# A change to a kernel

A Trainium2 kernel in raw Bass. Each change is traced through the code before it is run; then its result is given, and at the end why.

## The inputs

From the reference program:

~~~python
kernel_name = 'mk_macaron_d2_jaxref_r8_4b9b11'
~~~

The reference program's inputs, by name, type and shape:

~~~text
L0_attn_x: float32 [8, 512, 128]
L0_attn_ln1_g: float32 [128]
L0_attn_ln1_b: float32 [128]
L0_attn_ln2_g: float32 [128]
L0_attn_ln2_b: float32 [128]
L0_attn_Wq: float32 [128, 128]
L0_attn_bq: float32 [128]
L0_attn_Wk: float32 [128, 128]
L0_attn_bk: float32 [128]
L0_attn_Wv: float32 [128, 128]
L0_attn_bv: float32 [128]
L0_attn_Wi: float32 [128, 1]
L0_attn_bi: float32 [1]
L0_attn_Wf: float32 [128, 1]
L0_attn_bf: float32 [1]
L0_attn_Wo: float32 [128, 128]
L0_attn_bo: float32 [128]
L0_attn_W1: float32 [128, 384]
L0_attn_b1: float32 [384]
L0_attn_W2: float32 [384, 128]
L0_attn_b2: float32 [128]
L0_ffn_norm_w: float32 [128]
L0_ffn_w1: float32 [512, 128]
L0_ffn_w3: float32 [512, 128]
L0_ffn_w2: float32 [128, 512]
L0_ffn_gate_w: float32 [8, 128]
L0_ffn_a1: float32 [8, 16, 128]
L0_ffn_b1: float32 [8, 512, 16]
L0_ffn_a3: float32 [8, 16, 128]
L0_ffn_b3: float32 [8, 512, 16]
L0_ffn_a2: float32 [8, 16, 512]
L0_ffn_b2: float32 [8, 128, 16]
L1_attn_Wk: float32 [128, 128]
L1_attn_Wq: float32 [128, 128]
L1_attn_Wv: float32 [128, 128]
L1_attn_Wa: float32 [128, 128]
L1_attn_Wb: float32 [128, 128]
L1_ffn_centroids: float32 [8, 128]
L1_ffn_ln_g: float32 [8, 128]
L1_ffn_ln_b: float32 [8, 128]
L1_ffn_w1: float32 [8, 128, 512]
L1_ffn_b1: float32 [8, 512]
L1_ffn_w2: float32 [8, 512, 128]
L1_ffn_b2: float32 [8, 128]
~~~

## The kernel

This version passes the check below. Parts that the changes do not touch are left out, as marked.

~~~python
from contextlib import ExitStack
import numpy as np
import concourse.bass as bass
from concourse import mybir
F32 = mybir.dt.float32
F32R = mybir.dt.float32r
BF16 = mybir.dt.bfloat16
I32 = mybir.dt.int32
ALU = mybir.AluOpType
ACT = mybir.ActivationFunctionType
AX = mybir.AxisListType.X
P = 128
T = 4
# ... lines 14 to 19 left out
EPS_LN, EPS_RMS, EPS_DEN = 1e-5, 1e-6, 1e-6
# ... lines 21 to 27 left out
A_COL, MEAN_COL, ALPHA_COL, ID_COL, W = P, P + 1, P + 2, P + 3, P + 4
# ... lines 29 to 33 left out
    def __init__(self, sem, k=1):
        self.sem, self.k = sem, k
    def __call__(self, g, n=None):
        return self.sem, max(g * self.k + (self.k if n is None else n), 0)
def lane(n, count):
    return n if 0 <= n < count else None
class Slot:
    def __init__(self, m):
        self.m = m
        self.stat, self.pre, self.main, self.tail = (lane(m + n, MAINS) for n in (2, 1, 0, -1))
        self.a_stat, self.a_pre, self.a_gate, self.a_norm, self.a_up, self.a_down = (lane(m - n, NCH) for n in range(1, 7))
        self.r_stat, self.r_pre, self.r_sort = (lane(m - n, NCH) for n in (9, 10, 11))
SLOTS = [Slot(m) for m in range(-2, MAINS + 3)]
def build(nc, d, out):
    with ExitStack() as ctx:
        def sb(name, shape, dt=F32):
            return ctx.enter_context(nc.sbuf_tensor(name, shape, dt))
        def sem(name, per_item=1):
            return Sem(ctx.enter_context(nc.semaphore(name)), per_item)
        def tok(ap):
            return ap.rearrange("p (t d) -> p t d", t=T)
        def fl(ap):
            return ap.rearrange("p t d -> p (t d)")
        def rows(t):
            return slice(t * P, (t + 1) * P)
        bank = [ctx.enter_context(nc.psum_tensor(f"bank{i}", [P, S], F32)) for i in range(8)]
        x = sb("x", [P, NCH * T, P])
        ident = sb("ident", [P, P]); ident_bf = sb("ident_bf", [P, P], BF16)
        neghalf = sb("neghalf", [P, 2 * T])
        pri = sb("pri", [P, T, E])
        w2 = sb("w2", [P, J, P]); a2 = sb("a2", [P, J, P]); b2 = sb("b2", [P, P])
        gate = sb("gate", [P, E]); normw = sb("normw", [P, 1])
        vecs = sb("vecs", [P, 8]); bif = sb("bif", [P, 2]); half = sb("half", [P, 3]); wif = sb("wif", [P, 2])
        wi_b = sb("wi_b", [P, P]); wf_b = sb("wf_b", [P, P])
        wv = sb("wv", [P, P]); wo = sb("wo", [P, P])
        wm1 = sb("wm1", [P, JM * P]); bm1 = sb("bm1", [P, JM]); wm2 = sb("wm2", [P, JM, P])
        wk_l1 = sb("wk_l1", [P, P]); wq_l1 = sb("wq_l1", [P, P]); wv_l1 = sb("wv_l1", [P, P])
        waT = sb("waT", [P, P]); wbT = sb("wbT", [P, P])
        wak = sb("wak", [P, P]); gmat = sb("gmat", [P, P]); wuT = sb("wuT", [P, P])
# ... lines 73 to 78 stand in the diff
        oh = [sb(f"oh{i}", [P, T, E, R], BF16) for i in range(2)]
        mT = [[sb(f"mT{i}{k}", [P, S]) for k in range(2)] for i in range(2)]
        mdT = sb("mdT", [P, S])
        wT = [[sb(f"wT{i}{k}", [P, S]) for k in range(2)] for i in range(2)]
        ua, ud = [sb(f"ua{k}", [P, S]) for k in range(2)], [sb(f"ud{k}", [P, S]) for k in range(2)]
        sil = [sb(f"sil{i}", [P, S]) for i in range(2)]
        act_ = [[sb(f"act{s}{j}", [P, S]) for j in range(J)] for s in range(2)]
        gsum = [sb(f"gsum{i}", [P, S]) for i in range(2)]
        r1 = sb("r1", [P, S]); r2 = sb("r2", [P, S]); oT = sb("oT", [P, S])
        w1, w3, b1, b3 = act_[0]
        a1, a3 = act_[1][0][:, 0:P], act_[1][0][:, P:2 * P]
        stats_a = sb("stats_a", [P, T, 6]); part_a = sb("part_a", [P, 4, T])
        mv_a = [sb(f"mv_a{i}", [P, T]) for i in range(2)]; sc_a = [sb(f"sc_a{i}", [P, 4, T]) for i in range(2)]
        nb_a = [sb(f"nb_a{i}", [P, 2, T]) for i in range(2)]
        yn_a = sb("yn_a", [P, T, P]); ys = [sb(f"ys{i}", [P, T, P]) for i in range(2)]
        hT = sb("hT", [P, S])
        gi = sb("gi", [P, S]); gf = sb("gf", [P, S]); go = sb("go", [P, S])
        iv = sb("iv", [P, S]); num = sb("num", [P, S]); den = sb("den", [P, S]); oaT = sb("oaT", [P, S])
        denc = sb("denc", [P, 2, T])
        z, h2, h2T = sb("z", [P, T, P]), sb("h2", [P, T, P]), sb("h2T", [P, S])
        msq = [sb(f"msq{j}", [P, S]) for j in range(JM)]; moT = sb("moT", [P, S])
        stats_z = sb("stats_z", [P, T, 6]); part_z = sb("part_z", [P, 4, T])
        mv_z = sb("mv_z", [P, T]); sc_z = sb("sc_z", [P, 2, T]); nb_z = sb("nb_z", [P, T])
        lower = sb("lower", [P, P]); lower_bf = sb("lower_bf", [P, P], BF16); ones_bf = sb("ones_bf", [P, P], BF16); ones = sb("ones", [P, 1])
        token_i = sb("token_i", [P, NCH * T], I32); token = sb("token", [P, NCH * T])
        region = sb("region", [P, E]); one8 = sb("one8", [P, E]); tile_i = sb("tile_i", [P, MORE], I32)
        tile_no = sb("tile_no", [P, MORE]); place_i = sb("place_i", [P, QT], I32); place = sb("place", [P, QT])
        stats_r = sb("stats_r", [P, T, 6]); part_r = sb("part_r", [P, 4, T])
        mv_r = [sb(f"mv_r{i}", [P, T]) for i in range(2)]; sc_r = [sb(f"sc_r{i}", [P, 4, T]) for i in range(2)]
        nb_r = sb("nb_r", [P, T])
        yw4 = sb("yw", [P, 4, T, W]); yw = [yw4[:, i, :, :] for i in range(4)]
        zrow = yw4[:, :, :, :].rearrange("p i t w -> p (i t w)")
        yn4 = [w[:, :, 0:P] for w in yw]
        xnT = sb("xnT", [P, S])
        lg = sb("lg", [P, T, E]); gt = sb("gt", [P, T, E]); pr = sb("pr", [P, T, E]); mx1 = sb("mx1", [P, 2, T])
        oh1 = [sb(f"oh1{i}", [P, T + 1, E], BF16) for i in range(2)]
# ... lines 115 to 124 left out
        beyond = sb("beyond", [P, NT, QT])
        eb1r = sb("eb1r", [E * J, P]); eb1T = sb("eb1T", [P, E, J]); eb2r = sb("eb2r", [E, P]); eb2T = sb("eb2T", [P, E])
        rows_in = nc.dram_tensor("rows_in", [NROWS, W], F32, kind="Internal").ap()
        rows_out = nc.dram_tensor("rows_out", [NCH * S, P], F32, kind="Internal").ap()
        stats_l = sb("stats_l", [P, T, 6]); part_l = sb("part_l", [P, 4, T])
        mv_l = [sb(f"mv_l{i}", [P, T]) for i in range(2)]; sc_l = [sb(f"sc_l{i}", [P, 2, T]) for i in range(2)]
        yn_l = [yn_f, yn_a]
        yT, zT, pr_, pT = [tT, hT], mT[0], act_[0][0:2], act_[0][2:4]
        vu = [z, h2]
        nb_l = sb("nb_l", [P, T]); nmx = sb("nmx", [P, 2]); rs = sb("rs", [P, 2]); rsi = sb("rsi", [P, T])
        with nc.sbuf_tensor("split", [P, 29 * S], F32R) as split:
            def parts(n, width=S):
                return tuple(split[:, (n + k) * S:(n + k) * S + width] for k in range(2))
            w1s, w3s, b1s, b3s = parts(0), parts(2), parts(4), parts(6)
            a1s, a3s = (tuple(split[:, 8 * S + (k + i) * P:8 * S + (k + i + 1) * P] for k in range(2)) for i in (0, 2))
            ts = [parts(9), parts(11)]
            uas = [[parts(13 + 8 * p + 2 * i) for i in range(2)] for p in range(2)]
            uds = [[parts(17 + 8 * p + 2 * i) for i in range(2)] for p in range(2)]
        xin = [sb(f"xin{i}", [P, QT, W]) for i in range(4)]
        xlT = [sb(f"xlT{i}", [P, Q]) for i in range(2)]
        e1 = [sb(f"e1{i}", [P, J * P]) for i in range(3)]; e2 = [sb(f"e2{i}", [P, J, P]) for i in range(3)]
        hT_e = [sb(f"hT_e{i}", [P, J, Q]) for i in range(2)]
        ob = [sb(f"ob{i}", [P, QT, P]) for i in range(4)]; oT_e = [sb(f"oT_e{i}", [P, Q]) for i in range(2)]
        ids = [sb(f"ids{i}", [P, QT], I32) for i in range(4)]; share = [sb(f"share{i}", [P, QT]) for i in range(4)]
        whole = lambda *pairs: [(t[tuple([slice(None)] * len(d[n].shape))], d[n]) for n, t in pairs]
        first_loads = whole(("normw", normw), ("gate", gate))
        ffn_loads = [(a1, d["a1"]), (a3, d["a3"])] + whole(("b1", b1), ("w1", w1), ("b3", b3), ("w3", w3), ("a2", a2), ("w2", w2), ("b2", b2))
        loads = whole(
            ("wif", wif), ("wv", wv), ("wo", wo), ("wm1", wm1),
            ("bm1", bm1), ("wm2", wm2), ("wk_l1", wk_l1), ("wq_l1", wq_l1), ("wv_l1", wv_l1), ("waT", waT), ("wbT", wbT),
            ("cen", cen), ("lng", lng), ("lnb", lnb))
        loads += [(vecs[:, 0:7], d["vecs"]), (bif[:, :], d["bif"].to_broadcast([P, 2])),
                  (eb1r[:, :], d["eb1"].rearrange("o (n p) -> (o n) p", p=P)), (eb2r[:, :], d["eb2"].rearrange("o (n p) -> (o n) p", p=P))]
        first_loaded, ffn_loaded, weights_loaded = sem("first_loaded"), sem("ffn_loaded"), sem("weights_loaded")
        x0_loaded, x_loaded = sem("x0_loaded"), sem("x_loaded")
        zeroed, constants = sem("zeroed"), sem("constants", 4 + E)
# ... lines 161 to 167 stand in the diff
        u_ready, u_masked, u_high, u_low = sem("u_ready", 2), sem("u_masked", 4), sem("u_high", 4), sem("u_low", 4)
        h1_ready, h3_ready, silu_done, act_done, weighted = (
            sem(n, 8) for n in ("h1_ready", "h3_ready", "silu_done", "act_done", "weighted"))
        summed, w2_used, v_ready, r_done, r_ready = sem("summed", 4), sem("w2_used", 4), sem("v_ready", 2), sem("r_done", 2), sem("r_ready")
        out_ready, outT_saved, back_ready, xf_done = sem("out_ready"), sem("outT_saved"), sem("back_ready"), sem("xf_done")
        bn_a, stat_a, rstd_a, normed_a, ynT_a, hT_saved = (
            sem("bn_a", 4), sem("stat_a"), sem("rstd_a", 2), sem("normed_a", 2), sem("ynT_a"), sem("hT_saved"))
        gates_ready, gates_saved, gates_done, scan_steps, oa_ready = sem("gates_ready", 4), sem("gates_saved", 3), sem("gates_done", 3), sem("scan_steps", 3), sem("oa_ready")
        den_ready, den_steps, oab_ready, z_ready, z_added = sem("den_ready"), sem("den_steps", 2), sem("oab_ready"), sem("z_ready"), sem("z_added")
        bn_z, stat_z, rstd_z, normed_z, h2T_ready, h2T_saved = (
            sem("bn_z", 4), sem("stat_z"), sem("rstd_z", 2), sem("normed_z"), sem("h2T_ready"), sem("h2T_saved"))
        m_ready, m_saved, m_leaky, m_squared = sem("m_ready", 3), sem("m_saved", 3), sem("m_leaky", 3), sem("m_squared", 3)
        mo_ready, moT_saved, mback_ready, xa_done = sem("mo_ready"), sem("moT_saved"), sem("mback_ready"), sem("xa_done")
        bn_r, stat_r, rstd_r, inv_steps = sem("bn_r", 4), sem("stat_r"), sem("rstd_r", 2), sem("inv_steps", 2)
        numbered, normed_r, ynT_r, xnT_saved = sem("numbered"), sem("normed_r"), sem("ynT_r"), sem("xnT_saved")
        aff_ready, top1_steps, alpha_arg, alpha_tanh, alpha_ready = (
            sem("aff_ready"), sem("top1_steps", 6), sem("alpha_arg"), sem("alpha_tanh"), sem("alpha_ready"))
        rank_ready, rank_read, row_steps, rows_ready = (
            sem("rank_ready"), sem("rank_read"), sem("row_steps", 3), sem("rows_ready"))
        scattered = [sem(f"scattered{i}", 16 * T) for i in range(4)]
        routing_reset = sem("routing_reset")
        tab_steps, tabs_ready, beyond_steps, beyond_ready = (
            sem("tab_steps", 11), sem("tabs_ready"), sem("beyond_steps", 2), sem("beyond_ready", 2))
        tile_in = [sem(f"tile_in{i}", 16) for i in range(4)]
        wts_in = [sem(f"wts_in{i}", 32) for i in range(3)]
        tile_T, xlT_saved, hid_ready, relu_act, relu_dve, o_ready, ob_ready = (
            sem("tile_T"), sem("xlT_saved"), sem("hid_ready", 2), sem("relu_act", 2), sem("relu_dve", 2), sem("o_ready"), sem("ob_ready"))
        ids_ready, outT_e, oT_e_saved = sem("ids_ready"), sem("outT_e"), sem("oT_e_saved")
        tile_out = [sem(f"tile_out{i}", 16 * QT) for i in range(4)]
        based = sem("based")
        fetched = [sem(f"fetched{i}", 16) for i in range(NCH)]
        bn_l, stat_l, rstd_l, normed_l, ynT_l = (
            sem("bn_l", 4), sem("stat_l"), sem("rstd_l", 2), sem("normed_l"), sem("ynT_l"))
        yT_saved, zT_ready, zT_saved, v1_ready, v1_saved = (
            sem("yT_saved"), sem("zT_ready"), sem("zT_saved"), sem("v1_ready"), sem("v1_saved"))
        sc_ready, nmax_done, exp_done, pT_ready, pT_saved = (
# ... lines 204 to 228 left out
        def xc(c):
            return x[:, (c % NCH) * T:(c % NCH + 1) * T, :]
# ... lines 231 to 235 left out
        def _(sp):
# ... lines 237 to 249 left out
            for call in range(CALLS):
# ... lines 251 to 282 left out
                if call == 0:
                    for c in range(NCH):
                        sp.dma_start(xc(c), rows_out[c * S:(c + 1) * S, :].rearrange("(t p) d -> p t d", p=P)).then_inc(fetched[c].sem, 16)
        @block.tensor
        def _(pe):
# ... lines 288 to 308 left out
            def first_layer(s):
# ... lines 310 to 369 left out
                def pre_T():
                    if q is None:
                        return
                    pe.wait_ge(*normed_f(q))
                    pe.wait_ge(*u_masked(q - 1))
                    transpose4(BPRE, lambda t: yn_f[:, t, :]).then_inc(ynT_f.sem, 1)
# ... lines 376 to 731 left out
            keep_busy(34)
            pe.wait_ge(*scattered[3](NCH // 2 - 1))
            keep_busy(9)
            tiles(1, 4, expert)
        @block.scalar
        def _(act):
            af = nc.scalar.activation
            def products():
                act.wait_ge(prod_ready.sem, 2)
                af(wak[:, :], bank[0][:, 0:P], ACT.Copy).then_inc(prod_saved.sem, 1)
                af(wuT[:, :], bank[1][:, 0:P], ACT.Copy).then_inc(prod_saved.sem, 1)
                act.wait_ge(prod_ready.sem, 3)
                af(eb1T[:, :, :].rearrange("p e j -> p (e j)"), bank[3][:, 0:E * J], ACT.Copy)
                af(eb2T[:, :], bank[3][:, E * J:E * J + E], ACT.Copy).then_inc(prod_saved.sem, 1)
                act.wait_ge(prod_ready.sem, 4)
                af(gmat[:, :], bank[2][:, 0:P], ACT.Copy).then_inc(prod_saved.sem, 1)
            def first_layer(s):
                g, q, l = s.main, s.pre, s.tail
                def silu(k):
                    if g is None:
                        return
                    act.wait_ge(*h1_ready(g, k))
                    act.wait_ge(*act_done(g, k - 2))
                    af(sil[(k - 1) % 2][:, :], bank[BH1[STEPS[k - 1][0] % 2]][:, :], ACT.Silu).then_inc(silu_done.sem, 1)
                def pre_T():
                    if q is None:
                        return
                    act.wait_ge(*ynT_f(q))
                    act.wait_ge(*t_low(q - 1))
                    act.wait_ge(*h3_ready(q - 2))
                    if q == 0:
                        act.wait_ge(first_loaded.sem, 16 * len(first_loads))
                    af(tT[:, :], bank[BPRE][:, :], ACT.Copy, scale=normw[:, 0:1])
                    af(ts[q % 2][0], bank[BPRE][:, :], ACT.Copy, scale=normw[:, 0:1]).then_inc(t_ready.sem, 1)
                    if q == 0:
                        act.wait_ge(ffn_loaded.sem, 16 * len(ffn_loads))
# ... lines 768 to 773 stand in the diff
                    act.wait_ge(*delta(q))
                    act.wait_ge(*maskT_ready(q - 1))
                    af(th[:, :], dlt[:, :], ACT.Tanh, scale=0.5).then_inc(tanh_done.sem, 1)
                    act.wait_ge(*tanh_done(q))
                    af(wts[:, :], th[:, :], ACT.Copy, scale=-0.5, bias=0.5).then_inc(slot_w.sem, 1)
                def mask(n):
                    if q is None:
                        return
                    if n < 3:
                        act.wait_ge(*maskT_ready(q, n + 1))
                    else:
                        act.wait_ge(*maskT_saved(q, 3))
                    if n == 0:
                        act.wait_ge(*r_done(q - 2))
                    if n == 2:
                        act.wait_ge(*weighted(q - 2))
                    dst = (mT[q % 2] + wT[q % 2])[n]
                    if n < 3:
                        ins = af(dst[:, :], bank[BPRE][:, :], ACT.Copy)
                    else:
                        ins = af(dst[:, :], wT[q % 2][0][:, :], ACT.Copy, scale=-1.0, bias=1.0)
                    ins.then_inc(maskT_saved.sem, 1)
                def up_high(i):
                    if q is None:
                        return
                    act.wait_ge(*h3_ready(q - 2))
                    for k, (dst, src) in enumerate(((uas[q % 2][i][0], ua[i]), (uds[q % 2][i][0], ud[i]))):
                        act.wait_ge(*u_masked(q, 2 * i + k + 1))
                        af(dst, src[:, :], ACT.Copy).then_inc(u_high.sem, 1)
                def out_T():
                    if l is None:
                        return
                    act.wait_ge(*out_ready(l))
                    act.wait_ge(*back_ready(l - 1))
                    af(oT[:, :], bank[BOUT][:, :], ACT.Copy).then_inc(outT_saved.sem, 1)
                def a_mid_norm():
                    n = s.a_up
# ... lines 811 to 814 left out
                    for t in range(T):
                        last = af(h2[:, t, :], z[:, t, :], ACT.Identity, bias=nb_z[:, t:t + 1], scale=sc_z[:, 1, t:t + 1])
                    last.then_inc(normed_z.sem, 1)
                def a_out():
# ... lines 819 to 823 left out
                    af(moT[:, :], bank[BSIDE][:, :], ACT.Identity, bias=vecs[:, 6:7]).then_inc(moT_saved.sem, 1)
                def a_mid_T():
# ... lines 826 to 830 left out
                    af(h2T[:, :], bank[BV][:, :], ACT.Identity, bias=vecs[:, 3:4], scale=vecs[:, 2:3]).then_inc(h2T_saved.sem, 1)
                def a_mid(j):
# ... lines 833 to 837 left out
                    af(msq[j][:, :], bank[BV][:, :], ACT.Identity, bias=bm1[:, j:j + 1]).then_inc(m_saved.sem, 1)
# ... lines 839 to 844 left out
                def a_gate(i):
# ... lines 846 to 851 left out
                    af(dst[:, :], bank[BSIDE][:, :], ACT.Tanh, bias=half[:, i:i + 1], scale=0.5).then_inc(gates_saved.sem, 1)
                    act.wait_ge(*gates_saved(n, i + 1))
                    af(dst[:, :], dst[:, :], ACT.Copy, scale=0.5, bias=0.5).then_inc(gates_done.sem, 1)
                def a_norm(row):
# ... lines 856 to 863 left out
                    for t in range(T):
                        last = af((ys[n % 2], yn_a)[row][:, t, :], xc(n)[:, t, :], ACT.Identity, bias=nb_a[n % 2][:, row, t:t + 1],
                                  scale=sc_a[n % 2][:, 2 + row, t:t + 1])
                    last.then_inc(normed_a.sem, 1)
                def a_T():
# ... lines 869 to 871 left out
                    if n == 0:
                        act.wait_ge(weights_loaded.sem, 16 * len(loads))
                        for k, w in enumerate((wi_b, wf_b)):
                            af(w[:, :], wif[:, k:k + 1].to_broadcast([P, P]), ACT.Copy).then_inc(spread.sem, 1)
                        af(half[:, 0:2], bif[:, :], ACT.Copy, scale=0.5).then_inc(spread.sem, 1)
                        af(half[:, 2:3], vecs[:, 5:6], ACT.Copy, scale=0.5).then_inc(spread.sem, 1)
                        act.wait_ge(spread.sem, 4)
                    act.wait_ge(*ynT_a(n))
                    act.wait_ge(*gates_ready(n - 1))
                    af(hT[:, :], bank[BSIDE][:, :], ACT.Identity, bias=vecs[:, 1:2], scale=vecs[:, 0:1]).then_inc(hT_saved.sem, 1)
                silu(1)
                pre_T()
                a_T()
                silu(2)
                a_mid_norm()
                silu(3)
                a_norm(0)
                if s.m <= MAINS:
                    r_norm(s.r_pre)
                slot_weights()
                a_out()
                silu(4)
                out_T()
                silu(5)
                mask(0)
                a_mid_T()
                r_alpha(s.r_sort)
                r_T(s.r_pre, BSIDE)
                mask(1)
                silu(6)
                a_mid(0)
                mask(2)
                mask(3)
                a_gate(0)
                silu(7)
                a_mid(1)
                a_gate(1)
                a_mid(2)
                silu(8)
                up_high(0)
                a_gate(2)
                up_high(1)
                a_square(0)
                a_square(1)
                a_square(2)
                a_norm(1)
                if s.m >= MAINS:
                    r_norm(s.r_stat)
            def r_norm(n):
                if n is None:
                    return
                act.wait_ge(*rstd_r(n))
                if n == 0:
                    act.wait_ge(rows_zeroed.sem, 16 * (NROWS // P // ZROWS))
                act.wait_ge(*scattered[n % 4](n // 4 - 1))
                for t in range(T):
                    last = af(yn4[n % 4][:, t, :], xc(n)[:, t, :], ACT.Identity, bias=nb_r[:, t:t + 1], scale=sc_r[n % 2][:, 3, t:t + 1])
                last.then_inc(normed_r.sem, 1)
            def r_T(n, b):
                if n is None:
                    return
                act.wait_ge(*ynT_r(n))
                act.wait_ge(*aff_ready(n - 1))
                af(xnT[:, :], bank[b][:, :], ACT.Copy).then_inc(xnT_saved.sem, 1)
            def r_alpha(n):
                if n is None:
                    return
                act.wait_ge(*alpha_arg(n))
                act.wait_ge(*alpha_ready(n - 1))
                af(alt[:, :], ala[:, :], ACT.Tanh, scale=0.5).then_inc(alpha_tanh.sem, 1)
            kept = {}
            def expert(n0, n1, n2):
                if n0 is not None:
                    p, e = n0 % 2, experts(act, kept, n0)
                    act.wait_ge(*tile_T(n0))
                    act.wait_ge(*hid_ready(n0 - 2))
                    af(xlT[p][:, :], bank[6 + p][:, 0:Q], ACT.Identity, bias=lnb[:, e], scale=lng[:, e]).then_inc(xlT_saved.sem, 1)
                if n1 is not None:
                    p, e = n1 % 2, experts(act, kept, n1)
                    act.wait_ge(*hid_ready(n1, 1))
                    act.wait_ge(*outT_e(n1 - 2))
                    for j in range(2):
                        af(hT_e[p][:, j, :], bank[2 * p][:, j * Q:(j + 1) * Q], ACT.Relu, bias=eb1T[:, e, j]).then_inc(relu_act.sem, 1)
                if n2 is not None:
# ... lines 956 to 958 left out
                    for q in range(QT):
                        last = af(base[:, q, :], rows_[:, q, 0:P], ACT.Identity, bias=rows_[:, q, MEAN_COL:MEAN_COL + 1],
                                  scale=rows_[:, q, A_COL:A_COL + 1])
                    last.then_inc(based.sem, 1)
            def second_layer_slot(st, pre, main, r_st, srt):
                def weight(n):
# ... lines 965 to 970 left out
                    af(pr_[k][:, :], bank[k][:, :], ACT.Exp, bias=nmx[:, k:k + 1], accum_out=rs[:, k:k + 1]).then_inc(exp_done.sem, 1)
# ... lines 972 to 994 left out
                def y_norm():
# ... lines 996 to 999 left out
                    for t in range(T):
                        last = af(yn_l[st % 2][:, t, :], xc(st)[:, t, :], ACT.Identity, bias=nb_l[:, t:t + 1],
                                  scale=sc_l[st % 2][:, 1, t:t + 1])
# ... lines 1003 to 1028 left out
        def _(dve):
            v = nc.vector
            bc = lambda ap: ap.unsqueeze(2).to_broadcast([P, T, E])
            def aggregate(n, halves, tmp, mean, half, done, ready, squares):
                even, odd = (lambda i: halves[:, :, i]), (lambda i: halves[:, :, 3 + i])
                dve.wait_ge(*done(n, 1))
                v.tensor_tensor(tmp[:, 0, :], even(1), odd(1), ALU.add)
                v.tensor_tensor(tmp[:, 1, :], even(1), odd(1), ALU.subtract)
                v.tensor_tensor(tmp[:, 2, :], even(2), odd(2), ALU.add).then_inc(done.sem, 1)
                dve.wait_ge(*done(n, 2))
                v.tensor_scalar(mean[:, :], tmp[:, 0, :], half, None, ALU.mult)
                v.scalar_tensor_tensor(tmp[:, 3, :], tmp[:, 1, :], 0.25, tmp[:, 1, :], ALU.mult, ALU.mult).then_inc(done.sem, 1)
                dve.wait_ge(*done(n, 3))
                v.scalar_tensor_tensor(tmp[:, 0, :], tmp[:, 2, :], 1.0 / P, tmp[:, 3, :], ALU.mult, ALU.add).then_inc(done.sem, 1)
                dve.wait_ge(*done(n, 4))
                for dst, f, c in squares:
                    last = v.tensor_scalar(dst, tmp[:, 0, :], f, c, ALU.mult, ALU.add)
                last.then_inc(ready.sem, 1)
            def moments(src, stats, done):
                for t in range(T):
                    last = v.bn_stats(stats[:, t, :], src[:, t, :])
                last.then_inc(done.sem, 1)
            PLAIN = (1.0, EPS_LN)
            TWICE = (1.0 + EPS_LN, EPS_LN * EPS_LN)
            RMS = (1.0 + EPS_RMS, EPS_RMS * EPS_LN)
            def first_layer(s):
                g, q, l = s.main, s.pre, s.tail
                def act(k):
                    if g is None:
                        return
                    j, e = STEPS[k - 1]
                    a = act_[e][j]
                    dve.wait_ge(*silu_done(g, k))
                    dve.wait_ge(*h3_ready(g, k))
                    dve.wait_ge(*v_ready(g - 1, e + 1))
                    dve.wait_ge(*summed(g - 1, j + 1))
                    v.tensor_tensor(a[:, :], bank[BH3[j % 2]][:, :], sil[(k - 1) % 2][:, :], ALU.mult).then_inc(act_done.sem, 1)
                    dve.wait_ge(*act_done(g, k))
# ... lines 1067 to 1083 stand in the diff
                        return
                    if n == 0:
                        dve.wait_ge(x0_loaded.sem, 16)
                    elif n == 1:
                        dve.wait_ge(x_loaded.sem, 16)
                    elif n >= NCH:
# ... lines 1090 to 1096 stand in the diff
                    f = 5 * i
                    view = lambda c: bank[BPRE][:, c * T * E:(c + 1) * T * E].rearrange("p (t e) -> p t e", e=E)
                    l1, l2, gt2, pr2 = (view(c) for c in range(4))
                    lgt = (l1, l2)[i]
                    def link(ins, n):
                        ins.then_inc(top2_steps.sem, 1)
                        dve.wait_ge(*top2_steps(q, n))
                    if i == 0:
                        dve.wait_ge(*logits_ready(q))
                        dve.wait_ge(*maskT_ready(q - 1))
                    else:
                        dve.wait_ge(*onehots(q, 1))
                        link(v.scalar_tensor_tensor(l2, oh[0][:, :, :, 0], -3e38, l1, ALU.mult, ALU.add), 5)
                    link(v.tensor_reduce(mx[:, 2 * i, :], lgt, AX, ALU.max), f + 1)
                    link(v.tensor_tensor(gt2, lgt, bc(mx[:, 2 * i, :]), ALU.is_ge), f + 2)
                    link(v.tensor_tensor(pr2, gt2, pri[:, :, :], ALU.mult), f + 3)
                    link(v.tensor_reduce(mx[:, 2 * i + 1, :], pr2, AX, ALU.max), f + 4)
                    v.tensor_tensor(oh[i][:, :, :, :], pr2.unsqueeze(3).to_broadcast([P, T, E, R]),
                                    mx[:, 2 * i + 1, :].unsqueeze(2).unsqueeze(3).to_broadcast([P, T, E, R]), ALU.is_equal
                                    ).then_inc(onehots.sem, 1)
                    if i == 1:
                        dve.wait_ge(*tanh_done(q - 1))
                        v.tensor_tensor(dlt[:, :], mx[:, 2, :], mx[:, 0, :], ALU.subtract).then_inc(delta.sem, 1)
                def masked(i):
                    if q is None:
                        return
                    p = q % 2
                    dve.wait_ge(*u_ready(q, i + 1))
                    dve.wait_ge(*mdiff_ready(q))
                    dve.wait_ge(*u_low(q - 1))
                    v.tensor_tensor(ua[i][:, :], u_bank(q, i)[:, :], mT[p][0][:, :], ALU.mult).then_inc(u_masked.sem, 1)
                    v.tensor_tensor(ud[i][:, :], u_bank(q, i)[:, :], mdT[:, :], ALU.mult).then_inc(u_masked.sem, 1)
                def split_low(some):
                    if q != 0:
                        return
                    for n in some:
                        dst, w, f = SPLITS[n]
                        dve.wait_ge(weight_high.sem, n + 1)
                        v.scalar_tensor_tensor(dst[1], w, f, dst[0].bitcast(F32), ALU.mult, ALU.subtract).then_inc(weight_low.sem, 1)
# ... lines 1136 to 1147 left out
                def f_add():
# ... lines 1149 to 1151 left out
                    v.scalar_tensor_tensor(xc(l), tok(bank[BOUT][:, :]), 0.5, xc(l), ALU.mult, ALU.add).then_inc(xf_done.sem, 1)
                def a_stats():
# ... lines 1154 to 1157 left out
                    moments(xc(n), stats_a, bn_a)
                    dve.wait_ge(*normed_a(n - 2))
                    aggregate(n, stats_a, part_a, mv_a[n % 2], -0.5, bn_a, stat_a,
# ... lines 1161 to 1183 left out
                def a_mid_stats():
# ... lines 1185 to 1187 left out
                    aggregate(n, stats_z, part_z, mv_z, -0.5, bn_z, stat_z, [(sc_z[:, 0, :], *PLAIN)])
# ... lines 1189 to 1194 left out
                def a_add():
# ... lines 1196 to 1200 left out
                    v.tensor_tensor(xc(n), tok(bank[BSIDE][:, :]), xc(n), ALU.add).then_inc(xa_done.sem, 1)
                def a_scans():
                    n = s.a_gate
                    if n is None:
                        return
                    dve.wait_ge(*gates_done(n))
                    dve.wait_ge(*gates_ready(n))
                    dve.wait_ge(*den_ready(n - 1))
                    dve.wait_ge(*oa_ready(n - 1))
                    v.tensor_tensor_scan(den[:, :], gf[:, :], gi[:, :], 0.0, ALU.mult, ALU.add)
                    v.scalar_tensor_tensor(iv[:, :], bank[BSIDE][:, :], vecs[:, 4:5], gi[:, :], ALU.add, ALU.mult).then_inc(scan_steps.sem, 2)
                    dve.wait_ge(*scan_steps(n, 2))
                    v.tensor_tensor_scan(num[:, :], gf[:, :], iv[:, :], 0.0, ALU.mult, ALU.add).then_inc(scan_steps.sem, 1)
                r_factors(s.r_pre)
                act(1)
                split_low(LOW_DVE[:2])
                top2(0)
                act(2)
                a_den()
                top2(1)
                split_low(LOW_DVE[2:])
                second_values()
                a_mix()
                r_read(s.r_sort, BSIDE)
                a_mid_stats()
                act(3)
                r_top1(s.r_sort)
                act(4)
                a_add()
                f_stats()
                act(5)
                f_add()
                a_stats()
                act(6)
                r_stats(s.r_stat, xf_done, NCH)
                a_leaky(0)
                masked(0)
                act(7)
# ... lines 1239 to 1245 stand in the diff
                first_values()
            def r_stats(n, updated, first):
                if n is None:
                    return
                dve.wait_ge(*updated(n + first))
                moments(xc(n), stats_r, bn_r)
                dve.wait_ge(*normed_r(n - 1))
                dve.wait_ge(*numbered(n - 2))
                dve.wait_ge(*inv_steps(n - 2))
                aggregate(n, stats_r, part_r, mv_r[n % 2], -0.5, bn_r, stat_r, [(sc_r[n % 2][:, 0, :], *PLAIN), (sc_r[n % 2][:, 1, :], *TWICE)])
            def r_factors(n):
                if n is None:
                    return
                p, c, col = n % 2, n % NCH, lambda k: yw[n % 4][:, :, k:k + 1]
                dve.wait_ge(*rstd_r(n))
                v.tensor_tensor(invs[:, :], sc_r[p][:, 1, :], sc_r[p][:, 3, :], ALU.mult)
                v.tensor_scalar(rf[:, :], sc_r[p][:, 2, :], 0.5, 1.0, ALU.mult, ALU.add).then_inc(inv_steps.sem, 1)
                dve.wait_ge(*scattered[n % 4](n // 4 - 1))
                if n == 0:
                    dve.wait_ge(rows_zeroed.sem, 16 * (NROWS // P // ZROWS))
                v.tensor_scalar(col(MEAN_COL), mv_r[p][:, :].unsqueeze(2), -1.0, None, ALU.mult)
                v.tensor_copy(col(ID_COL), token[:, c * T:(c + 1) * T].unsqueeze(2))
                dve.wait_ge(*inv_steps(n, 1))
                v.tensor_tensor(col(A_COL), rf[:, :].unsqueeze(2), invs[:, :].unsqueeze(2), ALU.mult).then_inc(numbered.sem, 1)
                v.tensor_tensor(inv[p][:, :], invs[:, :], sc_r[p][:, 2, :], ALU.mult).then_inc(inv_steps.sem, 1)
            def r_read(n, b):
                if n is None:
                    return
                dve.wait_ge(*aff_ready(n))
                v.tensor_copy(lg[:, :, :].rearrange("p t e -> p (t e)"), bank[b][:, 0:T * E]).then_inc(top1_steps.sem, 1)
            def r_top1(n):
                if n is None:
                    return
                p = n % 2
                def link(ins, k):
                    ins.then_inc(top1_steps.sem, 1)
# ... lines 1282 to 1316 left out
            def tables(call):
# ... lines 1318 to 1327 left out
                link(v.tensor_tensor(cnt[:, :], nxt[:, :], region[:, :], ALU.subtract), 1)
# ... lines 1329 to 1331 left out
                v.tensor_tensor(climb[:, 0:E - 1], nxt[:, 1:E], nxt[:, 0:E - 1], ALU.subtract)
# ... lines 1333 to 1346 left out
                v.scalar_tensor_tensor(left[:, :], tab[:, 2, :], nxt[:, 0:1], row_f[:, :], ALU.add, ALU.subtract).then_inc(tab_steps.sem, 1)
# ... lines 1348 to 1379 left out
            def second_layer_slot(st, pre, main, r_st, srt):
# ... lines 1381 to 1392 left out
                def add(n):
# ... lines 1394 to 1397 left out
                    xi = xc(main)[:, n, :]
                    v.scalar_tensor_tensor(xi, bank[4 + n % 2][:, 0:P], rsi[:, n:n + 1], xi, ALU.mult, ALU.add).then_inc(ao_done.sem, 1)
                def y_stats():
# ... lines 1401 to 1403 left out
                    moments(xc(st), stats_l, bn_l)
                    dve.wait_ge(*normed_l(st - 2))
                    aggregate(st, stats_l, part_l, mv_l[st % 2], -0.5, bn_l, stat_l, [(sc_l[st % 2][:, 0, :], *PLAIN)])
# ... lines 1407 to 1437 left out
        def _(pool):
# ... lines 1439 to 1442 left out
                               pattern=[[-1, P]], channel_multiplier=1).then_inc(constants.sem, 1)
            pool.memset(neghalf[:, :], -0.5).then_inc(constants.sem, 1)
            pool.wait_ge(constants.sem, 1)
            pool.tensor_copy(ident_bf[:, :], ident[:, :]).then_inc(constants.sem, 1)
            for e in range(E):
                pool.memset(pri[:, :, e:e + 1], float(E - e)).then_inc(constants.sem, 1)
            pool.memset(ones[:, :], 1.0).then_inc(constants.sem, 1)
            pool.wait_ge(*constants(0))
            def first_layer(s):
                g, q, l = s.main, s.pre, s.tail
                def low():
                    if q is None:
                        return
                    pool.wait_ge(*t_ready(q))
                    pool.wait_ge(*h3_ready(q - 2))
                    pool.tensor_tensor(out=ts[q % 2][1], in0=tT[:, :], in1=ts[q % 2][0].bitcast(F32), op=ALU.subtract
                                       ).then_inc(t_low.sem, 1)
                    if q == 0:
                        for n in LOW_POOL:
                            dst, w, _ = SPLITS[n]
                            pool.wait_ge(weight_high.sem, n + 1)
                            pool.tensor_tensor(out=dst[1], in0=w, in1=dst[0].bitcast(F32), op=ALU.subtract).then_inc(weight_rest.sem, 1)
                def total(j):
                    if g is None:
                        return
                    pool.wait_ge(*weighted(g, STEP[j, 1]))
                    pool.wait_ge(*w2_used(g, j - 1))
                    pool.tensor_tensor(out=gsum[j % 2][:, :], in0=act_[0][j][:, :], in1=act_[1][j][:, :], op=ALU.add).then_inc(summed.sem, 1)
                def values():
                    if l is None:
                        return
                    pool.wait_ge(*r_done(l))
                    pool.tensor_tensor(out=r1[:, :], in0=r1[:, :], in1=r2[:, :], op=ALU.add).then_inc(r_ready.sem, 1)
                def f_scale():
                    n = s.stat
                    if n is None:
# ... lines 1479 to 1484 stand in the diff
                    pool.wait_ge(*maskT_saved(q, 2))
                    pool.wait_ge(*u_masked(q - 1))
                    pool.tensor_tensor(out=mdT[:, :], in0=mT[q % 2][1][:, :], in1=mT[q % 2][0][:, :], op=ALU.subtract
                                       ).then_inc(mdiff_ready.sem, 1)
                def up_low(i):
                    if q is None:
                        return
                    for k, (dst, src) in enumerate(((uas[q % 2][i], ua[i]), (uds[q % 2][i], ud[i]))):
                        pool.wait_ge(*u_high(q, 2 * i + k + 1))
                        pool.tensor_tensor(out=dst[1], in0=src[:, :], in1=dst[0].bitcast(F32), op=ALU.subtract).then_inc(u_low.sem, 1)
                def a_scale():
                    n = s.a_stat
                    if n is None:
                        return
                    pool.wait_ge(*stat_a(n))
                    sc = sc_a[n % 2]
                    pool.tensor_tensor(sc[:, 2:4, :], sc[:, 0:2, :], neghalf[:, :].rearrange("p (k t) -> p k t", t=T), ALU.pow
                                       ).then_inc(rstd_a.sem, 1)
                    pool.wait_ge(*rstd_a(n, 1))
                    pool.tensor_tensor(nb_a[n % 2][:, :, :], sc[:, 2:4, :], mv_a[n % 2][:, :].unsqueeze(1).to_broadcast([P, 2, T]), ALU.mult
                                       ).then_inc(rstd_a.sem, 1)
                def a_sum():
                    n = s.a_norm
                    if n is None:
                        return
                    pool.wait_ge(*z_ready(n))
                    pool.tensor_tensor(out=xc(n), in0=xc(n), in1=z[:, :, :], op=ALU.add).then_inc(z_added.sem, 1)
                def a_mid_scale():
                    n = s.a_norm
                    if n is None:
                        return
                    pool.wait_ge(*stat_z(n))
                    pool.tensor_tensor(sc_z[:, 1, :], sc_z[:, 0, :], neghalf[:, 0:T], ALU.pow).then_inc(rstd_z.sem, 1)
                    pool.wait_ge(*rstd_z(n, 1))
                    pool.tensor_tensor(nb_z[:, :], sc_z[:, 1, :], mv_z[:, :], ALU.mult).then_inc(rstd_z.sem, 1)
                def a_product():
# ... lines 1521 to 1644 left out
~~~

## The check

Each version is built for the chip and then run in the instruction-level simulator with its race detector on. The run must end, and the outputs must be finite and agree with the reference within bounds. A version can fail by a data race, a semaphore race, a deadlock, NaN or inf, wrong values, a read of memory that it has not written, or a refusal by the build. The simulator fills memory that was never written with NaN and refuses most reads of bytes that still belong to an earlier tile.

## Change 1, to the kernel above

~~~diff
--- before.py
+++ after.py
@@ -73,6 +73,7 @@
         cen = sb("cen", [P, E]); lng = sb("lng", [P, E]); lnb = sb("lnb", [P, E])
         stats_f = sb("stats_f", [P, T, 6]); part_f = sb("part_f", [P, 4, T])
         mv_f = [sb(f"mv_f{i}", [P, T]) for i in range(2)]; sc_f = [sb(f"sc_f{i}", [P, 2, T]) for i in range(2)]
+        nb_f = [sb(f"nb_f{i}", [P, T]) for i in range(2)]
         yn_f = sb("yn_f", [P, T, P])
         tT = sb("tT", [P, S])
         mx = sb("mx", [P, 4, T]); dlt = sb("dlt", [P, T]); th = sb("th", [P, T]); wts = sb("wts", [P, T])
@@ -161,7 +162,7 @@
         routing_constants, ranked, zrow_ready, rows_zeroed = sem("routing_constants", 8 + E), sem("ranked"), sem("zrow_ready"), sem("rows_zeroed")
         prod_ready, prod_saved, scaled, spread, weight_high, weight_low, weight_rest = (
             sem("prod_ready"), sem("prod_saved"), sem("scaled"), sem("spread"), sem("weight_high"), sem("weight_low"), sem("weight_rest"))
-        bn_f, stat_f, rstd_f, normed_f, ynT_f = sem("bn_f", 4), sem("stat_f"), sem("rstd_f"), sem("normed_f"), sem("ynT_f")
+        bn_f, stat_f, rstd_f, normed_f, ynT_f = sem("bn_f", 4), sem("stat_f"), sem("rstd_f", 2), sem("normed_f"), sem("ynT_f")
         t_ready, t_low, logits_ready, top2_steps = sem("t_ready"), sem("t_low"), sem("logits_ready"), sem("top2_steps", 9)
         onehots, delta, tanh_done, slot_w = sem("onehots", 2), sem("delta"), sem("tanh_done"), sem("slot_w")
         maskT_ready, maskT_saved, mdiff_ready = sem("maskT_ready", 3), sem("maskT_saved", 4), sem("mdiff_ready")
@@ -768,6 +769,15 @@
                         for dst, w, f in SPLITS:
                             af(dst[0], w, ACT.Copy, scale=f).then_inc(weight_high.sem, 1)
                         af(b2[:, :], b2[:, :], ACT.Copy, scale=LORA).then_inc(scaled.sem, 1)
+                def f_norm():
+                    n = s.stat
+                    if n is None:
+                        return
+                    act.wait_ge(*rstd_f(n))
+                    act.wait_ge(*ynT_f(n - 1))
+                    for t in range(T):
+                        last = af(yn_f[:, t, :], xc(n)[:, t, :], ACT.Identity, bias=nb_f[n % 2][:, t:t + 1], scale=sc_f[n % 2][:, 1, t:t + 1])
+                    last.then_inc(normed_f.sem, 1)
                 def slot_weights():
                     if q is None:
                         return
@@ -1067,17 +1077,6 @@
                     if k == 1:
                         dve.wait_ge(*maskT_saved(g))
                     v.tensor_tensor(a[:, :], a[:, :], wT[g % 2][e][:, :], ALU.mult).then_inc(weighted.sem, 1)
-                def f_norm():
-                    n = s.stat
-                    if n is None:
-                        return
-                    p = n % 2
-                    dve.wait_ge(*rstd_f(n))
-                    dve.wait_ge(*ynT_f(n - 1))
-                    for t in range(T):
-                        last = v.tensor_scalar(yn_f[:, t, :], xc(n)[:, t, :], mv_f[p][:, t:t + 1], sc_f[p][:, 1, t:t + 1],
-                                               ALU.subtract, ALU.mult)
-                    last.then_inc(normed_f.sem, 1)
                 def f_stats():
                     n = s.stat
                     if n is None:
@@ -1090,7 +1089,7 @@
                         dve.wait_ge(*xa_done(n - NCH))
                     moments(xc(n), stats_f, bn_f)
                     dve.wait_ge(*normed_f(n - 2))
-                    aggregate(n, stats_f, part_f, mv_f[n % 2], 0.5, bn_f, stat_f, [(sc_f[n % 2][:, 0, :], *RMS)])
+                    aggregate(n, stats_f, part_f, mv_f[n % 2], -0.5, bn_f, stat_f, [(sc_f[n % 2][:, 0, :], *RMS)])
                 def top2(i):
                     if q is None:
                         return
@@ -1239,7 +1238,6 @@
                 masked(1)
                 act(8)
                 a_leaky(1)
-                f_norm()
                 r_rows(s.r_sort, BSIDE)
                 a_leaky(2)
                 a_scans()
@@ -1479,6 +1477,8 @@
                         return
                     pool.wait_ge(*stat_f(n))
                     pool.tensor_tensor(sc_f[n % 2][:, 1, :], sc_f[n % 2][:, 0, :], neghalf[:, 0:T], ALU.pow).then_inc(rstd_f.sem, 1)
+                    pool.wait_ge(*rstd_f(n, 1))
+                    pool.tensor_tensor(nb_f[n % 2][:, :], sc_f[n % 2][:, 1, :], mv_f[n % 2][:, :], ALU.mult).then_inc(rstd_f.sem, 1)
                 def mask_diff():
                     if q is None:
                         return
~~~

### Trace

1. The diff, hunk by hunk.
 - Buffers: adds `nb_f`, two SBUF tensors of [128, 4] F32, 16 bytes of data per partition each.
 - Semaphores: `rstd_f` goes from one count per item to two.
 - ACT: a nested `def f_norm()` in the scalar `first_layer`. It reads `xc(n)`, `nb_f`, `sc_f`, writes `yn_f`, and increments `normed_f`.
 - DVE: the old `def f_norm()` goes, with its waits `rstd_f(n)` and `ynT_f(n - 1)` and its increment of `normed_f`.
 - DVE `f_stats`: half becomes -0.5, so `mv_f` holds minus the mean.
 - DVE slot list: the call `f_norm()` goes.
 - Pool `f_scale`: a wait `rstd_f(n, 1)` and a product of rstd and `mv_f` into `nb_f`, with a second `rstd_f` increment.

2. Space and legality. `nb_f` is small and no total can be formed from the printed lines, so no sum is made. The Pool product has SBUF operands of one shape [128, 4], the form `a_mid_scale` uses for `nb_z`. The ACT form `Identity` with [P, 1] bias and scale computes scale * in + bias, as the Trainium skill's ScalarE page gives. Nothing illegal is seen.

3. Arithmetic. `aggregate` writes mean = `half` * (even + odd). With half -0.5 this is -mean. The ALU products on `tmp[:, 1, :]` and `tmp[:, 2, :]` do not use `half`, so the variance stays. Pool gives nb = rstd * (-mean), and x * rstd + nb = (x - mean) * rstd. This equals the old subtract-then-multiply up to rounding, provided the instruction runs.

4. Counts on `rstd_f`. For n = 0: `pow` raises it to 1, the wait `rstd_f(0, 1)` asks 0 * 2 + 1 = 1, and the product raises it to 2. The ACT wait `rstd_f(0)` would ask 2. For n = 1 the values are 3, 3, 4 and 4. A middle item n = 5 gives 11, 11, 12 and 12. The counts fit. The Pool wait also orders the product after the `pow` whose result it reads.

5. Does Pool see `mv_f` complete? DVE writes the mean after `done(n, 2)`; the following `scalar_tensor_tensor` increments `done`, then come the waits for 3 and 4, and the last instruction increments `stat_f`. VectorE is a strict FIFO and the mean write precedes instructions whose completions are waited on. `pool.wait_ge(*stat_f(n))` comes before both Pool instructions, so that read is ordered.

6. Who issues the new ACT `f_norm`? It is a closure inside the scalar `first_layer(s)`, and a Python definition emits no instruction. The slot list of that function is printed without a gap: `silu(1)`, `pre_T()`, `a_T()`, `silu(2)`, `a_mid_norm()`, `silu(3)`, `a_norm(0)`, the conditional `r_norm(s.r_pre)`, `slot_weights()`, `a_out()`, `silu(4)`, `out_T()`, `silu(5)`, `mask(0)`, `a_mid_T()`, `r_alpha`, `r_T`, `mask(1)`, `silu(6)`, `a_mid(0)`, `mask(2)`, `mask(3)`, `a_gate(0)`, `silu(7)`, `a_mid(1)`, `a_gate(1)`, `a_mid(2)`, `silu(8)`, `up_high(0)`, `a_gate(2)`, `up_high(1)`, three `a_square`, `a_norm(1)`, the conditional `r_norm(s.r_stat)`. No `f_norm()` stands there.

7. Could a call sit in a left-out line or in a hunk? Hunk offsets settle the second part: the definition hunk moves 768 to 769 and adds nine lines, offset 10, and the next hunk is 1067 to 1077, still offset 10. Nothing else is inserted in the scalar block. A left-out line is unchanged; a scalar helper calling `f_norm()` there would have named a function that the scalar `first_layer` did not define in the passing version. Code outside `first_layer` cannot reach the nested name. So no instruction of the new function is traced.

8. Who else increments `normed_f`? In the printed code only the removed DVE block did, and the replacement is not issued. The old DVE call is removed, and the DVE definition too, so the semaphore stays at 0. `yn_f` also has no first-layer writer left.

9. First trips. Slot m = -2 has `stat` = 0 and `pre` = None. DVE runs `f_stats` for n = 0: its wait `normed_f(-2)` asks max(-2 + 1, 0) = 0 and passes. Pool brings `rstd_f` to 2. Nobody writes `yn_f`.
 Slot m = -1 has `pre` = 0, `stat` = 1. PE executes `pe.wait_ge(*normed_f(q))` with q = 0, asking 1. The value is 0 and no producer exists, so PE stops there. The transpose behind it would increment `ynT_f`; ACT's `pre_T` waits `ynT_f(0)`, asking 1, and stops too.

10. The rest follows. DVE's `top2(0)` for q = 0 waits `logits_ready(0)`. Its producer is in left-out PE lines, but PE is blocked before the input can be transposed. Pool's `low()` waits `t_ready(0)`, which ACT signals after its blocked wait. A later slot's `f_stats` with n = 2 would ask `normed_f(0)` = 1 and could not pass either.

11. Could another fault come earlier? The uninitialised `yn_f` is read only behind the PE wait that never passes, so NaN or an unwritten read is not reached. For the pair n = 0 and n = 1, `nb_f`, `mv_f` and `sc_f` use different halves, so the Pool reads of item 0 do not meet DVE writes of item 1. Shared `stats_f` and `part_f` are touched only by DVE, and its own waits on `bn_f` in `aggregate` order their reuse. The removed DVE wait on `rstd_f` guarded only the removed reads in these trips. No race is found before the stop.

12. Weighing. The scaling product, sign and counts hold up. The missing call is certain on every schedule: PE's first `normed_f` wait asks 1 of a semaphore that nothing raises. The forecast is a deadlock in slot m = -1, before any output is made.

Verdict before the run: it deadlocks (chance of passing: 2 in 100).

### Result

The version deadlocked.

~~~text
DeadlockException: Deadlock detected!
simulate(): machine quiescent with 7 timeline(s) still parked — deadlock:
  Core 0: PE is stuck at I-1250 (EventSemaphore, just before kernel.py:292): normed_f (Sem121) is 0 and must be >= 1. Nothing found on this core adds to it.
  Core 0: PL is stuck at I-14983 (EventSemaphore, just before kernel.py:1456): t_ready (Sem123) is 0 and must be >= 1. ACT I-6458 (Activation, kernel.py:766) would add 1, but comes 4 instructions after I-6455, where ACT is stuck; 15 more instructions would add to it.
  Core 0: ACT is stuck at I-6455 (EventSemaphore, just before kernel.py:765): ynT_f (Sem122) is 0 and must be >= 1. PE I-1254 (Matmult, kernel.py:292) would add 1, but comes 4 instructions after I-1250, where PE is stuck; 15 more instructions would add to it.
  Core 0: DVE is stuck at I-9652 (TensorScalarPtr, kernel.py:1134): weight_high (Sem115) is 0 and must be >= 1. ACT I-6460 (Activation, kernel.py:770) would add 1, but comes 5 instructions after I-6455, where ACT is stuck; 5 more instructions would add to it.
  Core 0: SP is stuck at I-84 (DMACopy, kernel.py:250): zrow_ready (Sem109) is 0 and must be >= 1. PL I-15034 (Memset, kernel.py:1604) would add 1, but comes 30 instructions after I-14983, where PL is stuck.
~~~

## Trying a fix

Steps 6 to 9 found this fault. PE's I-1250 waits for `normed_f` (Sem121), 0 against 1, and nothing adds to it. ACT's I-6455 then waits on `ynT_f`, Pool's I-14983 on `t_ready`, DVE's I-9652 on `weight_high`. The scalar slot list must call `f_norm()`.

~~~diff
--- before.py
+++ after.py
@@ -925,4 +925,5 @@
                 a_square(1)
                 a_square(2)
+                f_norm()
                 a_norm(1)
                 if s.m >= MAINS:
~~~

The call raises `normed_f` once per item, before the next slot's PE transpose asks for it. It stands after `up_high(1)` and the squares, so Pool work ahead of `f_scale` that needs those should not close a cycle. `ynT_f(n - 1)` comes from the same slot's `pre_T`. `normed_f(n - 2)` still guards reuse of `mv_f` and `sc_f`, and through `stat_f` that of `nb_f`. Left-out Pool order and changed rounding near a routing tie remain small risks. Chance of passing: 87 in 100.

The patched version passed the check.

The run confirms that the one added call supplies what PE waited for, and that the change's sign, scaling and `rstd_f` counts hold within the check's bounds; the patched version was not run on a chip. The patch cures the fault and keeps the whole change. The forecast's remark on Pool work ahead of `f_scale` guessed at left-out order. Other positions in the slot list were not tested by this run.

## Why change 1 failed

The deciding rule, that a wait for a nonzero count needs an increment that is really issued, comes from the code and the message: a Python definition emits no instruction. Before the change, the DVE slot list called its own `f_norm()`, which wrote `yn_f` and raised `normed_f`. The Trainium skill's page on debugging hangs lists unsatisfiable semaphore waits as a cause, so a chip would be expected to hang too (not run).

The trace in hindsight. Steps 6 and 8 decided it, and step 9 gives the count and the first two blocked engines as reported; its slot follows from the code, since the message names none. Step 10 is incomplete: it names `top2(0)` for DVE, while `split_low(LOW_DVE[:2])` comes earlier in the slot, and there DVE stops. Step 7 inferred that left-out lines hold no call; the message bears this out. The arithmetic of step 3 was never exercised for `yn_f` in the failing run; the patched version is consistent with it and with the `rstd_f` counts of step 4.

To carry over. When a nested helper moves from one engine's block to another, check that the new engine's code calls it, and that each semaphore the removed block incremented still has issued increments that reach every count waited for and do not themselves depend on that wait.
